# A change to a kernel

A Trainium2 kernel in Tile for eight cores. Each change is traced through the code before it is run; then its result is given, and at the end why.

## The inputs

From the reference program:

~~~python
kernel_name = 'mk_audio_tower_d1_tok_audfeat768_r4_43c7cb'
~~~

The reference program's inputs, by name, type and shape, before any split over the cores:

~~~text
x: bfloat16 [64, 256, 192]
L0_tok_gamma: bfloat16 [192]
L0_tok_beta: bfloat16 [192]
L0_tok_w: bfloat16 [192]
L0_tok_b: bfloat16 [1]
L0_attn_w_key: bfloat16 [512, 192]
L0_attn_w_value: bfloat16 [512, 192]
L0_attn_w_query: bfloat16 [512, 192]
L0_attn_w_gate: bfloat16 [8, 192]
L0_attn_w_out: bfloat16 [192, 512]
L0_ffn_gate_w: bfloat16 [192, 16]
L0_ffn_gate_b: bfloat16 [16]
L0_ffn_bias: bfloat16 [16]
L0_ffn_Wu: bfloat16 [16, 192, 128]
L0_ffn_bu: bfloat16 [16, 128]
L0_ffn_Wg: bfloat16 [16, 192, 128]
L0_ffn_bg: bfloat16 [16, 128]
L0_ffn_Wd: bfloat16 [16, 128, 192]
L0_ffn_bd: bfloat16 [16, 192]
L0_ffn_sWu: bfloat16 [192, 128]
L0_ffn_sbu: bfloat16 [128]
L0_ffn_sWg: bfloat16 [192, 128]
L0_ffn_sbg: bfloat16 [128]
L0_ffn_sWd: bfloat16 [128, 192]
L0_ffn_sbd: bfloat16 [192]
~~~

## The kernel

This version passes the check below. Lines that stand in the diff are not repeated here, as marked.

~~~python
import contextlib
import ml_dtypes
import numpy as np
import concourse.bass as bass
import concourse.tile as tile
from concourse import mybir
F32 = mybir.dt.float32
I32 = mybir.dt.int32
BF = mybir.dt.bfloat16
ALU = mybir.AluOpType
ACTF = mybir.ActivationFunctionType
# ... lines 12 to 17 stand in the diff
EPS = 1e-5
TINY = -1e-30
NC_ = 6
QC = 4 * S
LAST = S - 160
TN = [128] * 5 + [4 * LAST]
NG = 6
def input_shard_spec():
    return {}
def _consts():
    p = np.arange(128)
    s = p % 32
    t32 = np.tile(np.arange(32), 4)
    t19 = np.tile(np.arange(LAST), 4)
    hi = np.zeros((128, D))
    hi[np.arange(64), 128 + np.arange(64)] = 1
    hi[64 + np.arange(64), np.arange(64)] = 1
    mask = np.zeros((128, 204))
    mask[:, :128] = np.where(t32[None, :] > s[:, None], DECAY ** t32[None, :], 0.0)
    mask[:, 128:] = np.where(t19[None, :] > s[:, None], DECAY ** t19[None, :], 0.0)
    j = np.arange(256)
    thr = [np.where(j[None, :] < (128 * t + p)[:, None], TINY, 0.0) for t in range(2)]
    hb = [("eye", np.eye(128)), ("thr0", thr[0]), ("thr1", thr[1]),
          ("iota", np.broadcast_to(np.arange(D)[None, :], (128, D)))]
    h2 = [("ihi", hi), ("d32", np.broadcast_to(DECAY ** t32[None, :], (128, 128))),
          ("d19", np.broadcast_to(DECAY ** t19[None, :], (128, 4 * LAST)))]
    f = [("mask", mask), ("cg", np.stack([DECAY ** (-(32.0 * c + s) - 1.0) for c in range(NC_)], 1))]
    out = []
    for group, dt in ((hb, ml_dtypes.bfloat16), (h2, ml_dtypes.bfloat16), (f, np.float32)):
        off, cols = {}, 0
        for name, a in group:
            off[name] = (cols, cols + a.shape[1])
            cols += a.shape[1]
        out.append((np.concatenate([a for _, a in group], 1).astype(dt), off))
    code = np.ascontiguousarray(np.broadcast_to((15 - np.arange(E, dtype=np.int32))[None, :], (128, E)))
    return out, code
def kernel(tc: tile.TileContext, ins: dict, outs: list) -> None:
    nc = tc.nc
    V = nc.vector
    A = nc.scalar
    G = nc.gpsimd
    T = nc.tensor
    out = outs[0][:, :, :]
    ins = {k: v[tuple(slice(None) for _ in v.shape)] for k, v in ins.items()}
    x = ins["x"]
    ((c1, o1), (c2, o2), (c3, o3)), code = _consts()
    c1_d = nc.inline_tensor(c1, name="c1_d")
    c2_d = nc.inline_tensor(c2, name="c2_d")
    c3_d = nc.inline_tensor(c3, name="c3_d")
    code_d = nc.inline_tensor(code, name="code_d")
    wt_d = nc.dram_tensor("wt_d", [NG, E, 256], BF)
    with contextlib.ExitStack() as es:
        P1 = es.enter_context(tc.sbuf_pool(name="p1", bufs=1))
        W2 = es.enter_context(tc.sbuf_pool(name="w2", bufs=2))
        W3 = es.enter_context(tc.sbuf_pool(name="w3", bufs=3))
        W4 = es.enter_context(tc.sbuf_pool(name="w4", bufs=4))
        PS = es.enter_context(tc.psum_pool(name="ps", bufs=1))
        def ps(tag, bufs, shape=(128, 512), dt=F32):
            return PS.tile(list(shape), dt, tag=tag, bufs=bufs, name=tag)
        def misc(shape=(128, 512), dt=F32):
            return ps("misc", 2, shape, dt)
        def ubank(shape=(128, 512), dt=F32):
            return ps("u", 2, shape, dt)
        def gbank(shape=(128, 512), dt=F32):
            return ps("g", 2, shape, dt)
        def ybank(shape=(128, 2, D), dt=F32):
            return ps("y", 2, shape, dt)
        x0 = P1.tile([128, 1, 2, 2 * D], BF, name="x0")
        xs = P1.tile([128, NB, 2, 2 * D], BF, name="xs")
        k1 = P1.tile([128, c1.shape[1]], BF, name="k1")
        k2 = P1.tile([128, c2.shape[1]], BF, name="k2")
        k3 = P1.tile([128, c3.shape[1]], F32, name="k3")
        cod = P1.tile([128, E], I32, name="cod")
        C1 = lambda n: k1[:, o1[n][0]:o1[n][1]]
        C2 = lambda n: k2[:, o2[n][0]:o2[n][1]]
        C3 = lambda n: k3[:, o3[n][0]:o3[n][1]]
        eye = C1("eye")
        gb_ = P1.tile([128, 3, D], BF, name="gb_")
        tb = P1.tile([128, 1], BF, name="tb")
        wk = P1.tile([128, 4, D], BF, name="wk")
        wv = P1.tile([128, 4, D], BF, name="wv")
        wq = P1.tile([128, 4, D], BF, name="wq")
        wo = P1.tile([128, 2, 512], BF, name="wo")
        wgr = P1.tile([8, 256], BF, name="wgr")
        NE = E + 1
        wul = P1.tile([128, NE, HID], BF, name="wul")
        wgl = P1.tile([128, NE, HID], BF, name="wgl")
        whi = P1.tile([128, NE, HID], BF, name="whi")
        wd = P1.tile([128, NE, D], BF, name="wd")
        brow = P1.tile([64, HID], BF, name="brow")
        bdt = P1.tile([128, D], BF, name="bdt")
        gwl = P1.tile([128, 2, E], BF, name="gwl")
        gbb = P1.tile([128, 2, E], BF, name="gbb")
        pid = nc.sync.partition_id()
        q = nc.sync
        dmy = P1.tile([128, 1], F32, name="dmy")
        V.memset(dmy[:], 0.0)
        A.activation(out=dmy[:], in_=dmy[:], func=ACTF.Silu)
        def bcast(nm, n=D):
            return ins[nm].unsqueeze(0).to_broadcast([128, n])
        def load_x(b):
            q.dma_start(out=xs[:, b:b + 2, :, D:2 * D].rearrange("p b t d -> p (b t) d"),
                        in_=x[bass.ds(pid * NB + b, 2)].rearrange("b (t p) d -> p (b t) d", t=2))
        q.dma_start(out=x0[:, 0, :, D:2 * D], in_=x[0].rearrange("(t p) d -> p t d", t=2))
        q.dma_start(out=gb_[:, 0], in_=bcast("L0_tok_gamma"))
        q.dma_start(out=gb_[:, 1], in_=bcast("L0_tok_w"))
        q.dma_start(out=k1[:], in_=c1_d[:, :])
        q.dma_start(out=wk[:], in_=ins["L0_attn_w_key"].rearrange("(a p) d -> p a d", p=128))
        q.dma_start(out=wv[:], in_=ins["L0_attn_w_value"].rearrange("(a p) d -> p a d", p=128))
        load_x(0)
        load_x(2)
        q.dma_start(out=wq[:], in_=ins["L0_attn_w_query"].rearrange("(a p) d -> p a d", p=128))
        q.dma_start(out=wo[:, 0], in_=ins["L0_attn_w_out"][0:128])
        q.dma_start(out=wo[0:64, 1], in_=ins["L0_attn_w_out"][128:192])
        load_x(4)
        load_x(6)
        g = nc.gpsimd
        G.memset(wgr[:], 0.0)
# ... lines 136 to 159 stand in the diff
        q.dma_start(out=whi[64:128, E], in_=ins["L0_ffn_sWg"][128:192])
        q.dma_start(out=wd[:, E], in_=ins["L0_ffn_sWd"][:, :])
        for e0, e1 in ((0, 3), (3, E)):
            q.dma_start(out=wul[:, e0:e1], in_=ins["L0_ffn_Wu"][e0:e1, 0:128].rearrange("e d h -> d e h"))
            q.dma_start(out=wgl[:, e0:e1], in_=ins["L0_ffn_Wg"][e0:e1, 0:128].rearrange("e d h -> d e h"))
            q.dma_start(out=whi[0:64, e0:e1], in_=ins["L0_ffn_Wu"][e0:e1, 128:192].rearrange("e d h -> d e h"))
            q.dma_start(out=whi[64:128, e0:e1], in_=ins["L0_ffn_Wg"][e0:e1, 128:192].rearrange("e d h -> d e h"))
            q.dma_start(out=wd[:, e0:e1], in_=ins["L0_ffn_Wd"][e0:e1].rearrange("e h d -> h e d"))
        gw = P1.tile([128, D], F32, name="gw")
# ... lines 169 to 194 stand in the diff
                    V.bn_stats(out=st[:, i], in_=xpart(xt, b0 + b, t))
                    V.bn_aggr(out=mv[:, i], in_=st[:, i])
# ... lines 197 to 227 stand in the diff
                T.transpose(t_[0:64, 1, a * 128:(a + 1) * 128], w[:, a, 128:192], eye)
# ... lines 229 to 234 stand in the diff
        T.transpose(wgT[:, 8:16], wgr[:, 128:256], eye[0:8, 0:8])
# ... lines 236 to 241 stand in the diff
            for a in range(2):
                aa = a2 * 2 + a
# ... lines 244 to 290 stand in the diff
                    h = hb * 4 + h4
                    r0 = 64 * (h % 2)
                    for i, (l, r) in enumerate([(kT0, wq), (vT0, woT)]):
                        T.matmul(kv[32 * h4:32 * h4 + 32, i * D:(i + 1) * D],
                                 lhsT=l[r0:r0 + 64, h // 2, 32 * c:32 * c + 32], rhs=r[r0:r0 + 64, h // 2],
# ... lines 296 to 301 stand in the diff
                    T.transpose(kt[:, hb, blk], Kg[:, c, hb, 128 * blk:128 * blk + 128], eye)
            A.activation(out=KT[:, c], in_=kt[:], func=ACTF.Copy, scale=float(DECAY ** (32 * c)))
            if c < NC_ - 1:
                for blk in range(2):
                    for hb in range(2):
# ... lines 307 to 312 stand in the diff
            xD = P1.tile([128, 2, QC], BF, name="xD%d" % qd)
            xTs[qd], xDs[qd] = xT, xD
            for k in range(3):
                pa = banks[0]()
# ... lines 317 to 323 stand in the diff
                if k < 2:
                    G.tensor_tensor(out=xD[:, k, 0:512].rearrange("p (c s) -> p c s", c=4),
                                    in0=xT[:, k, 0:512].rearrange("p (c s) -> p c s", c=4),
                                    in1=C2("d32").unsqueeze(1).to_broadcast([128, 4, 128]), op=ALU.mult)
                yield
                pb = banks[1]((128, QC - 512))
# ... lines 330 to 336 stand in the diff
                    G.tensor_tensor(out=xD[:, k, 512:640], in0=xT[:, k, 512:640], in1=C2("d32"), op=ALU.mult)
                    G.tensor_tensor(out=xD[:, k, 640:QC], in0=xT[:, k, 640:QC], in1=C2("d19"), op=ALU.mult)
                yield
        grp = {}
        def front(gi):
            qd, g3 = divmod(gi, 3)
            xT, xD = xTs[qd], xDs[qd]
            ns = [TN[2 * g3], TN[2 * g3 + 1]]
            last = ns[1] != 128
            h1 = W4.tile([128, 2, D], F32, name="h1")
            xtT = W4.tile([128, 2, 256], BF, name="xtT")
            wbf = W2.tile([128, 2, 128], BF, name="wbf")
            mv2 = W2.tile([128, 2, 2], F32, name="mv2")
            st2 = W2.tile([128, 2, 6], F32, name="st2")
            rst = W2.tile([128, 2], F32, name="rst")
            xt = W2.tile([128, 2, 256], BF, name="xt")
            G.memset(wbf[:], 0.0)
            G.memset(wbf[:, :, 16:17], 1.0)
            sp = misc((128, 2, 2, 128))
            for j in range(2):
                c = 2 * g3 + j
                for hb in range(2):
                    for blk in range(2):
                        T.matmul(sp[:, j, hb, 0:ns[j]], lhsT=KT[:, c, hb, blk], rhs=xT[:, blk, c * 128:c * 128 + ns[j]],
                                 start=(j == 0 and hb == 0 and blk == 0), stop=(blk == 1), skip_group_check=True)
            sT = W2.tile([128, 2, 2, 128], BF, name="sT")
            mk = C3("mask")
            if not last:
                V.tensor_tensor(out=sT[:].rearrange("p j h n -> p (j h) n"), in0=sp[:].rearrange("p j h n -> p (j h) n"),
                                in1=mk[:, 0:128].unsqueeze(1).to_broadcast([128, 4, 128]), op=ALU.mult)
            else:
                V.tensor_tensor(out=sT[:, 0], in0=sp[:, 0], in1=mk[:, 0:128].unsqueeze(1).to_broadcast([128, 2, 128]),
                                op=ALU.mult)
# ... lines 370 to 376 stand in the diff
                cs = slice(c * 128, c * 128 + n)
                o = hp[0:n, j]
                mm = [(hp[0:n, j, 0:128], xT[:, 0, cs], eye), (hp[0:n, j, 128:192], xT[:, 1, cs], C2("ihi")[:, 128:192]),
                      (hp[0:n, j, 0:64], xT[:, 1, cs], C2("ihi")[:, 0:64]), (hp[0:n, j, 64:192], xT[:, 2, cs], eye)]
                mm = [(hp[0:n, j], xT[:, 1, cs], C2("ihi")), mm[0], mm[3]]
                if c > 0:
                    mm += [(o, xD[:, blk, cs], Mb[:, c, blk]) for blk in range(2)]
                mm += [(o, sT[:, j, hb, 0:n], Vp[:, c, hb]) for hb in range(2)]
                for i, (o_, l, r) in enumerate(mm):
                    T.matmul(o_, lhsT=l, rhs=r, start=(i == 0 and j == 0), stop=(i == len(mm) - 1), skip_group_check=True)
            if last:
                V.memset(mv2[:], 1.0)
                G.memset(h1[:, 1], 0.0)
            for j in range(2):
                V.bn_stats(out=st2[0:ns[j], j], in_=hp[0:ns[j], j])
                V.bn_aggr(out=mv2[0:ns[j], j], in_=st2[0:ns[j], j])
            if last:
                A.copy(h1[:, 0], hp[:, 0])
                A.copy(h1[0:ns[1], 1], hp[0:ns[1], 1])
            else:
                A.copy(h1[:], hp[:])
            V.tensor_scalar(out=rst[:], in0=mv2[:, :, 1], scalar1=EPS, scalar2=None, op0=ALU.add)
            G.tensor_tensor(out=rst[:], in0=rst[:], in1=mhalf[:], op=ALU.pow)
            nm2 = W2.tile([128, 2], F32, name="nm2")
            V.scalar_tensor_tensor(out=nm2[:], in0=mv2[:, :, 0], scalar=-1.0, in1=rst[:], op0=ALU.mult, op1=ALU.mult)
            for j in range(2):
                A.activation(out=xt[:, j, 0:D], in_=h1[:, j], func=ACTF.Identity, scale=rst[:, j:j + 1],
# ... lines 404 to 417 stand in the diff
                for blk in range(2):
                    T.matmul(lgp[:, j], lhsT=xtT[:, blk, j * 128:(j + 1) * 128], rhs=gwl[:, blk],
                             start=(j == 0 and blk == 0), stop=(blk == 1), skip_group_check=True)
            lg = W2.tile([128, 2, E], F32, name="lg")
            bc = lambda a: a.unsqueeze(2).to_broadcast([128, 2, E])
            row = lambda a: a.unsqueeze(1).to_broadcast([128, 2, E])
            V.tensor_tensor(out=lg[:], in0=lgp[:], in1=row(gbb[:, 0]), op=ALU.add)
            r3 = W2.tile([128, 2], F32, name="r3")
            V.tensor_reduce(out=r3[:], in_=lg[:], axis=AX.X, op=ALU.max)
            V.tensor_tensor(out=lg[:], in0=lg[:], in1=bc(r3[:]), op=ALU.subtract)
            th = W2.tile([128, 2, E], F32, name="th")
            A.activation(out=th[:], in_=lg[:], func=ACTF.Tanh, scale=0.5)
            V.tensor_scalar(out=lg[:], in0=th[:], scalar1=-1.0, scalar2=1.0, op0=ALU.mult, op1=ALU.add)
            V.reciprocal(lg[:], lg[:])
            pr = W2.tile([128, 2, E], F32, name="pr")
            V.scalar_tensor_tensor(out=pr[:], in0=th[:], scalar=1.0, in1=lg[:], op0=ALU.add, op1=ALU.mult)
            V.tensor_reduce(out=r3[:], in_=pr[:], axis=AX.X, op=ALU.add)
            V.reciprocal(r3[:], r3[:])
            V.tensor_tensor(out=pr[:], in0=pr[:], in1=bc(r3[:]), op=ALU.mult)
            s_ = W2.tile([128, 2, E], F32, name="s_")
            V.tensor_tensor(out=s_[:], in0=pr[:], in1=row(bpos[:]), op=ALU.add)
            gs = W2.tile([128, 2, 8], F32, name="gs")
            s2 = s_[:].rearrange("p t (g k) -> p t g k", k=2)
            V.tensor_tensor(out=gs[:], in0=s2[:, :, :, 0], in1=s2[:, :, :, 1], op=ALU.add)
            crow = lambda n: cod[:, 16 - n:16].unsqueeze(1).to_broadcast([128, 2, n])
            V.scalar_tensor_tensor(out=gs[:].bitcast(I32), in0=gs[:].bitcast(I32), scalar=-16, in1=crow(8),
                                   op0=ALU.bitwise_and, op1=ALU.bitwise_or)
            V.scalar_tensor_tensor(out=s_[:].bitcast(I32), in0=s_[:].bitcast(I32), scalar=-16, in1=crow(16),
                                   op0=ALU.bitwise_and, op1=ALU.bitwise_or)
            m8 = W2.tile([128, 2, 8], F32, name="m8")
            for j in range(2):
                V.max(out=m8[:, j], in_=gs[:, j])
            V.tensor_tensor(out=gs[:], in0=gs[:], in1=m8[:, :, 3:4].to_broadcast([128, 2, 8]), op=ALU.is_ge)
            V.tensor_tensor(out=s2, in0=s2, in1=gs[:].unsqueeze(3).to_broadcast([128, 2, 8, 2]), op=ALU.mult)
            n8 = W2.tile([128, 2, 8], F32, name="n8")
            for j in range(2):
                V.max(out=n8[:, j], in_=s_[:, j])
# ... lines 455 to 474 stand in the diff
        PAIRS = [(E, 0)] + [(e, e + 1) for e in range(1, 15, 2)] + [(15,)]
        def up(gi, pair):
            d = grp[gi]
            xtT = d["xtT"]
            gn = sum(d["ns"])
            U = ubank((128, 2, 256))
            Gt = gbank((128, 2, 256))
            for i, e in enumerate(pair):
                T.matmul(U[:, i, 0:gn], lhsT=wul[:, e], rhs=xtT[:, 0, 0:gn], start=(i == 0), stop=False,
                         skip_group_check=True)
                T.matmul(Gt[:, i, 0:gn], lhsT=wgl[:, e], rhs=xtT[:, 0, 0:gn], start=(i == 0), stop=False,
                         skip_group_check=True)
            for i, e in enumerate(pair):
                T.matmul(U[:, i, 0:gn], lhsT=whi[0:64, e], rhs=xtT[0:64, 1, 0:gn], start=False, stop=True,
                         skip_group_check=True)
                T.matmul(Gt[:, i, 0:gn], lhsT=whi[64:128, e], rhs=xtT[64:128, 1, 0:gn], start=False, stop=True,
                         skip_group_check=True)
            su = W3.tile([128, 2, 256], BF, name="su")
            act = W3.tile([128, 2, 256], BF, name="act")
            for i, e in enumerate(pair):
                A.activation(out=su[:, i, 0:gn], in_=U[:, i, 0:gn], func=ACTF.Silu, bias=bias[:, e:e + 1])
            for i, e in enumerate(pair):
# ... lines 497 to 502 stand in the diff
                res = [(E, act[:, 0]), (0, aw[:, 1])]
            else:
                k = len(pair)
                G.tensor_tensor(out=aw[:, 0:k, 0:gn], in0=act[:, 0:k, 0:gn], in1=d["wb"][:, pair[0]:pair[0] + k, 0:gn],
                                op=ALU.mult)
                res = [(e, aw[:, i]) for i, e in enumerate(pair)]
            return res
        def down(gi, first, res, final):
            d = grp[gi]
            ns = d["ns"]
            if first:
                d["y"] = ybank()
                for j in range(2):
                    T.matmul(d["y"][0:ns[j], j], lhsT=d["wT"][:, j * 128:j * 128 + ns[j]], rhs=bdt[:], start=(j == 0),
                             stop=False, skip_group_check=True)
            y = d["y"]
            for e, a in res:
                for j in range(2):
                    T.matmul(y[0:ns[j], j], lhsT=a[:, j * 128:j * 128 + ns[j]], rhs=wd[:, e], start=False,
                             stop=final, skip_group_check=True)
            if final:
                yo = W2.tile([128, 2, D], BF, name="yo")
                if d["last"]:
                    G.memset(yo[:, 1], 0.0)
                    for j in range(2):
                        V.tensor_tensor(out=yo[0:ns[j], j], in0=y[0:ns[j], j], in1=d["h1"][0:ns[j], j], op=ALU.add)
                else:
                    V.tensor_tensor(out=yo[:], in0=y[:], in1=d["h1"][:], op=ALU.add)
                ev = evs[gi]
                inc = cc.remote_dma_broadcast_einops(ev[:], yo[:].rearrange("p a d -> p (a d)"), remote_sem=cc.sems[gi],
                                                     repeat="R p f -> S p R f")
                cc.wait_inc(cc.sems[gi], inc or 16, acquire=[ev[:]])
        def store(gi):
            if gi < NG - 1:
                for _ in range(5):
                    yield
            ns, ev = grp[gi]["ns"], evs[gi]
            qd, g3 = divmod(gi, 3)
            for j in range(2):
                c = 2 * g3 + j
                n4 = ns[j] // 4
                for b4 in range(4):
                    nc.sync.dma_start(
                        out=out.rearrange("(r w) s d -> s w r d", r=8)[32 * c:32 * c + n4, qd * 4 + b4],
# ... lines 547 to 583 stand in the diff
~~~

## The check

Each version is built for the chip and then run in the instruction-level simulator with its race detector on. The run must end, and the outputs must be finite and agree with the reference within bounds. A version can fail by a data race, a semaphore race, a deadlock, NaN or inf, wrong values, a read of memory that it has not written, or a refusal by the build. The simulator fills memory that was never written with NaN and refuses most reads of bytes that still belong to an earlier tile. Tile gives a tile its slot at its first write; tiles of one tag take their slots in the order in which the code first writes them, while other ready work may be reordered; a deadlock over slots is found when the kernel is built.

## Change 1, to the kernel above

~~~diff
--- before.py
+++ after.py
@@ -12,6 +12,8 @@
 AX = mybir.AxisListType
 PE = mybir.EngineType.PE
 SP = mybir.EngineType.SP
+DVE = mybir.EngineType.DVE
+ACT = mybir.EngineType.Activation
 NB, D, S = 8, 192, 179
 NH, E, HID = 8, 16, 128
 DECAY = 0.95
@@ -136,24 +138,24 @@
         g.dma_start(out=gb_[:, 2], in_=bcast("L0_tok_beta"))
         g.dma_start(out=tb[:], in_=bcast("L0_tok_b", 1))
         g.dma_start(out=wgr[:, 0:D], in_=ins["L0_attn_w_gate"][:, :])
-        g.dma_start(out=k3[:], in_=c3_d[:, :])
-        g.dma_start(out=k2[:], in_=c2_d[:, :])
         mhalf = P1.tile([128, 2], F32, name="mhalf")
-        V.memset(mhalf[:], -0.5)
-        V.memset(bdt[:], 0.0)
-        V.memset(gwl[:], 0.0)
-        V.memset(brow[:], 0.0)
+        G.memset(mhalf[:], -0.5)
+        G.memset(bdt[:], 0.0)
+        G.memset(gwl[:], 0.0)
+        G.memset(brow[:], 0.0)
+        q.dma_start(out=k3[:], in_=c3_d[:, :])
+        q.dma_start(out=k2[:], in_=c2_d[:, :])
         q.dma_start(out=gwl[:, 0], in_=ins["L0_ffn_gate_w"][0:128])
         q.dma_start(out=gwl[0:64, 1], in_=ins["L0_ffn_gate_w"][128:192])
         q.dma_start(out=gbb[:, 0], in_=bcast("L0_ffn_gate_b", E))
         q.dma_start(out=gbb[:, 1], in_=bcast("L0_ffn_bias", E))
         q.dma_start(out=cod[:], in_=code_d[:, :])
-        g.dma_start(out=brow[0:16], in_=ins["L0_ffn_bu"][:, :])
-        g.dma_start(out=brow[16:17], in_=ins["L0_ffn_sbu"].unsqueeze(0))
-        g.dma_start(out=brow[32:48], in_=ins["L0_ffn_bg"][:, :])
-        g.dma_start(out=brow[48:49], in_=ins["L0_ffn_sbg"].unsqueeze(0))
-        g.dma_start(out=bdt[0:16], in_=ins["L0_ffn_bd"][:, :])
-        g.dma_start(out=bdt[16:17], in_=ins["L0_ffn_sbd"].unsqueeze(0))
+        q.dma_start(out=brow[0:16], in_=ins["L0_ffn_bu"][:, :])
+        q.dma_start(out=brow[16:17], in_=ins["L0_ffn_sbu"].unsqueeze(0))
+        q.dma_start(out=brow[32:48], in_=ins["L0_ffn_bg"][:, :])
+        q.dma_start(out=brow[48:49], in_=ins["L0_ffn_sbg"].unsqueeze(0))
+        q.dma_start(out=bdt[0:16], in_=ins["L0_ffn_bd"][:, :])
+        q.dma_start(out=bdt[16:17], in_=ins["L0_ffn_sbd"].unsqueeze(0))
         q.dma_start(out=wul[:, E], in_=ins["L0_ffn_sWu"][0:128])
         q.dma_start(out=wgl[:, E], in_=ins["L0_ffn_sWg"][0:128])
         q.dma_start(out=whi[0:64, E], in_=ins["L0_ffn_sWu"][128:192])
@@ -169,26 +171,23 @@
         cst = P1.tile([128, 1], F32, name="cst")
         junk0 = P1.tile([128, D], F32, name="junk0")
         eyef = P1.tile([128, 128], F32, name="eyef")
-        V.tensor_tensor(out=gw[:], in0=gb_[:, 0], in1=gb_[:, 1], op=ALU.mult)
-        V.scalar_tensor_tensor(out=junk0[:], in0=gb_[:, 2], scalar=1.0, in1=gb_[:, 1], op0=ALU.mult, op1=ALU.mult,
-                               accum_out=cst[:])
-        V.tensor_tensor(out=cst[:], in0=cst[:], in1=tb[:], op=ALU.add)
-        V.tensor_copy(eyef[:], eye)
         def lnpart(xt, b, t):
             return xt[:, b, t, 0:D]
         def xpart(xt, b, t):
             return xt[:, b, t, D:2 * D]
         def blk3(xt, b, t, k):
             return xt[:, b, t, 128 * k:128 * k + 128]
-        def stats(xt, b0, nb, nm, pool_oh):
+        def stats(xt, b0, nb, nm, oh_eng):
             n2 = nb * 2
             st = P1.tile([128, n2, 6], F32, name=nm + "st")
             mv = P1.tile([128, n2, 2], F32, name=nm + "mv")
             dc = P1.tile([128, n2], F32, name=nm + "dc")
             rs = P1.tile([128, n2], F32, name=nm + "rs")
+            nmr = P1.tile([128, n2], F32, name=nm + "nmr")
             sc = P1.tile([128, n2], F32, name=nm + "sc")
             rk = P1.tile([128, n2], F32, name=nm + "rk")
             oh = P1.tile([128, nb, 2, D], BF, name=nm + "oh")
+            ohs[nm] = oh
             for b in range(nb):
                 for t in range(2):
                     i = b * 2 + t
@@ -197,31 +196,57 @@
                     j = W2.tile([128, D], BF, name="junk")
                     V.scalar_tensor_tensor(out=j[:], in0=xpart(xt, b0 + b, t), scalar=mv[:, i, 0:1], in1=gw[:],
                                            op0=ALU.subtract, op1=ALU.mult, accum_out=dc[:, i:i + 1])
-            V.tensor_scalar(out=rs[:], in0=mv[:, :, 1], scalar1=EPS, scalar2=None, op0=ALU.add)
-            G.tensor_tensor(out=rs[:], in0=rs[:], in1=mhalf[:, 0:1].to_broadcast([128, n2]), op=ALU.pow)
-            nmr = P1.tile([128, n2], F32, name=nm + "nmr")
-            V.scalar_tensor_tensor(out=nmr[:], in0=mv[:, :, 0], scalar=-1.0, in1=rs[:], op0=ALU.mult, op1=ALU.mult)
+                    if i == n2 - 1:
+                        V.tensor_scalar(out=rs[:], in0=mv[:, :, 1], scalar1=EPS, scalar2=None, op0=ALU.add)
+                        G.tensor_tensor(out=rs[:], in0=rs[:], in1=mhalf[:, 0:1].to_broadcast([128, n2]), op=ALU.pow)
+                    yield
             V.tensor_tensor(out=sc[:], in0=dc[:], in1=rs[:], op=ALU.mult)
             V.tensor_scalar(out=sc[:], in0=sc[:], scalar1=cst[:], scalar2=None, op0=ALU.add)
-            for b in range(nb):
+            V.scalar_tensor_tensor(out=nmr[:], in0=mv[:, :, 0], scalar=-1.0, in1=rs[:], op0=ALU.mult, op1=ALU.mult)
+            def spread(b):
                 sb = (ubank if b % 2 else gbank)((128, 256))
                 for t in range(2):
                     i = b * 2 + t
                     T.matmul(sb[:, t * 128:(t + 1) * 128], lhsT=sc[:, i:i + 1].to_broadcast([128, 128]),
                              rhs=eyef[:], start=(t == 0), stop=True, skip_group_check=True)
+                    A.activation(out=lnpart(xt, b0 + b, t), in_=xpart(xt, b0 + b, t), func=ACTF.Identity,
+                                 scale=rs[:, i:i + 1], bias=nmr[:, i:i + 1])
+                return sb
+            sb = spread(0)
+            yield
+            for b in range(nb):
+                nx = spread(b + 1) if b + 1 < nb else None
                 for t in range(2):
                     i = b * 2 + t
-                    A.activation(out=lnpart(xt, b0 + b, t), in_=xpart(xt, b0 + b, t), func=ACTF.Identity,
-                                 scale=rs[:, i:i + 1], bias=nmr[:, i:i + 1])
                     j = W2.tile([128, 256], BF, name="junk2")
                     V.scalar_tensor_tensor(out=j[:], in0=sb[:], scalar=sc[:, i:i + 1], in1=C1("thr%d" % t),
                                            op0=ALU.subtract, op1=ALU.is_gt, accum_out=rk[:, i:i + 1])
-                    (G if pool_oh else V).tensor_scalar(out=oh[:, b, t], in0=C1("iota"), scalar1=rk[:, i:i + 1],
-                                                        scalar2=None, op0=ALU.is_equal)
-            return oh
-        oh0 = stats(x0, 0, 1, "z", False)
+                    oh_eng.tensor_scalar(out=oh[:, b, t], in0=C1("iota"), scalar1=rk[:, i:i + 1],
+                                         scalar2=None, op0=ALU.is_equal)
+                sb = nx
+                yield
+        ohs = {}
+        order = es.enter_context(contextlib.ExitStack())
+        order.enter_context(tc.manual_schedule(engines={PE, DVE, ACT, SP}))
+        wz = P1.tile([128, 256], BF, name="wz")
+        G.memset(wz[:], 0.0)
+        def warm(n):
+            t_ = misc((128, 256))
+            for _ in range(n):
+                T.matmul(t_[:], lhsT=wz[:, 0:128], rhs=wz[:], start=True, stop=True)
+        warm(24)
+        z = stats(x0, 0, 1, "z", V)
+        o = stats(xs, 0, 4, "o", V)
+        w_ = stats(xs, 4, 4, "w", G)
+        V.tensor_copy(eyef[:], eye)
+        V.tensor_tensor(out=gw[:], in0=gb_[:, 0], in1=gb_[:, 1], op=ALU.mult)
+        next(z)
+        next(z)
+        V.scalar_tensor_tensor(out=junk0[:], in0=gb_[:, 2], scalar=1.0, in1=gb_[:, 1], op0=ALU.mult, op1=ALU.mult,
+                               accum_out=cst[:])
+        V.tensor_tensor(out=cst[:], in0=cst[:], in1=tb[:], op=ALU.add)
         wT = {}
-        for nm, w in (("k", wk), ("v", wv)):
+        def turn(nm, w):
             t_ = ubank((128, 2, 512), BF)
             for a in range(4):
                 T.transpose(t_[:, 0, a * 128:(a + 1) * 128], w[:, a, 0:128], eye)
@@ -229,6 +254,9 @@
             wT[nm] = P1.tile([128, 2, 512], BF, name="wT" + nm)
             A.copy(wT[nm][:, 0], t_[:, 0])
             A.copy(wT[nm][0:64, 1], t_[0:64, 1])
+        turn("k", wk)
+        next(z)
+        turn("v", wv)
         wgT = misc((128, 16), BF)
         wgs = P1.tile([128, 16], BF, name="wgs")
         T.transpose(wgT[:, 0:8], wgr[:, 0:128], eye[0:8, 0:8])
@@ -236,6 +264,17 @@
         A.copy(wgs[:], wgT[:])
         wge = P1.tile([128, 16, 64], BF, name="wge")
         G.tensor_copy(wge[:], wgs[:].unsqueeze(2).to_broadcast([128, 16, 64]))
+        next(o)
+        next(z)
+        lnT0 = P1.tile([128, 2, D], BF, name="lnT0")
+        tp = misc((128, 2, D))
+        for blk in range(2):
+            for t in range(2):
+                T.matmul(tp[:, blk], lhsT=blk3(x0, 0, t, blk), rhs=ohs["z"][:, 0, t], start=(t == 0), stop=(t == 1),
+                         skip_group_check=True)
+        V.memset(lnT0[:, :, S:D], 0.0)
+        next(o)
+        V.tensor_copy(lnT0[:, :, 0:S], tp[:, :, 0:S])
         woT = P1.tile([128, 4, D], BF, name="woT")
         for a2 in range(2):
             t_ = misc((128, 2, 256), BF)
@@ -244,47 +283,36 @@
                 T.transpose(t_[:, a, 0:128], wo[:, 0, aa * 128:(aa + 1) * 128], eye)
                 T.transpose(t_[:, a, 128:192], wo[0:64, 1, aa * 128:(aa + 1) * 128], eye[0:64, 0:64])
             A.activation(out=woT[:, 2 * a2:2 * a2 + 2], in_=t_[:, :, 0:D], func=ACTF.Copy, scale=0.05)
-        lnT0 = P1.tile([128, 2, D], BF, name="lnT0")
-        tp = misc((128, 2, D))
-        for blk in range(2):
-            for t in range(2):
-                T.matmul(tp[:, blk], lhsT=blk3(x0, 0, t, blk), rhs=oh0[:, 0, t], start=(t == 0), stop=(t == 1),
-                         skip_group_check=True)
-        V.memset(lnT0[:, :, S:D], 0.0)
-        V.tensor_copy(lnT0[:, :, 0:S], tp[:, :, 0:S])
         kT0 = P1.tile([128, 4, D], BF, name="kT0")
         vT0 = P1.tile([128, 4, D], BF, name="vT0")
         kb = [slice(0, 128), slice(0, 64)]
         for a in range(4):
             kv = ubank((128, 2, D))
             zz = gbank((128, D))
+            for blk in range(2):
+                T.matmul(zz[:], lhsT=wge[kb[blk], 8 * blk + 2 * a:8 * blk + 2 * a + 2].rearrange("p a c -> p (a c)"),
+                         rhs=lnT0[kb[blk], blk], start=(blk == 0), stop=(blk == 1))
             for i, nm in enumerate("kv"):
                 for blk in range(2):
                     T.matmul(kv[:, i], lhsT=wT[nm][kb[blk], blk, a * 128:(a + 1) * 128], rhs=lnT0[kb[blk], blk],
                              start=(i == 0 and blk == 0), stop=(blk == 1), skip_group_check=True)
-            for blk in range(2):
-                T.matmul(zz[:], lhsT=wge[kb[blk], 8 * blk + 2 * a:8 * blk + 2 * a + 2].rearrange("p a c -> p (a c)"), rhs=lnT0[kb[blk], blk], start=(blk == 0), stop=(blk == 1))
             th = W2.tile([128, D], F32, name="th0")
             A.activation(out=th[:], in_=zz[:], func=ACTF.Tanh, scale=0.5)
             A.copy(kT0[:, a], kv[:, 0])
+            next(o)
             V.scalar_tensor_tensor(out=vT0[:, a], in0=th[:], scalar=1.0, in1=kv[:, 1], op0=ALU.add, op1=ALU.mult)
-        oh = [None, None]
-        oh[0] = stats(xs, 0, 4, "o", False)
-        bT = misc((128, 64), BF)
-        T.transpose(bT[:], brow[:], eye[0:64, 0:64])
+        next(o)
+        next(o)
         bias = P1.tile([128, 64], F32, name="bias")
-        A.copy(bias[:], bT[:])
         bmin = P1.tile([128, 1], F32, name="bmin")
-        V.tensor_reduce(out=bmin[:], in_=gbb[:, 1], axis=AX.X, op=ALU.min)
         bpos = P1.tile([128, E], F32, name="bpos")
-        V.tensor_scalar(out=bpos[:], in0=gbb[:, 1], scalar1=bmin[:], scalar2=None, op0=ALU.subtract)
         Kg = P1.tile([128, NC_, 2, 256], BF, name="Kg")
         Vp = P1.tile([128, NC_, 2, D], BF, name="Vp")
         KT = P1.tile([128, NC_, 2, 2, 128], BF, name="KT")
         Mb = P1.tile([128, NC_, 2, D], BF, name="Mb")
         G.memset(Kg[:, :, :, D:256], 0.0)
         mps = ybank()
-        for c in range(NC_):
+        def chunk(c):
             for hb in range(2):
                 kv = (ubank if hb else gbank)((128, 2 * D))
                 for h4 in range(4):
@@ -296,6 +324,7 @@
                                  start=(i == 0), stop=(i == 1), tile_position=(r0, 32 * h4), skip_group_check=True)
                 A.activation(out=Kg[:, c, hb, 0:D], in_=kv[:, 0:D], func=ACTF.Copy, scale=C3("cg")[:, c:c + 1])
                 V.tensor_copy(Vp[:, c, hb], kv[:, D:2 * D])
+            yield
             kt = misc((128, 2, 2, 128), BF)
             for hb in range(2):
                 for blk in range(2):
@@ -307,6 +336,7 @@
                         T.matmul(mps[:, blk], lhsT=Kg[:, c, hb, 128 * blk:128 * blk + 128], rhs=Vp[:, c, hb],
                                  start=(c == 0 and hb == 0 and blk == 0), stop=(hb == 1), skip_group_check=True)
                 A.activation(out=Mb[:, c + 1], in_=mps[:], func=ACTF.Copy, scale=float(DECAY ** (32 * (c + 1))))
+            yield
         xTs, xDs = {}, {}
         def gather(qd, banks):
             xT = P1.tile([128, 3, QC], BF, name="xT%d" % qd)
@@ -317,7 +347,7 @@
                 for b4 in range(4):
                     for t in range(2):
                         o = pa[:].rearrange("p (c b s) -> p c b s", c=4, b=4)[:, :, b4]
-                        r = oh[qd][:, b4, t, 0:128].rearrange("p (c s) -> p c s", c=4)
+                        r = ohs['ow'[qd]][:, b4, t, 0:128].rearrange("p (c s) -> p c s", c=4)
                         T.matmul(o, lhsT=blk3(xs, qd * 4 + b4, t, k), rhs=r, start=(b4 == 0 and t == 0), stop=(t == 1),
                                  skip_group_check=True)
                 V.tensor_copy(xT[:, k, 0:512], pa[:])
@@ -330,7 +360,7 @@
                 for b4 in range(4):
                     for (a0, n0, n1) in ((b4 * 32, 128, 160), (128 + b4 * LAST, 160, S)):
                         for t in range(2):
-                            T.matmul(pb[:, a0:a0 + n1 - n0], lhsT=blk3(xs, qd * 4 + b4, t, k), rhs=oh[qd][:, b4, t, n0:n1],
+                            T.matmul(pb[:, a0:a0 + n1 - n0], lhsT=blk3(xs, qd * 4 + b4, t, k), rhs=ohs['ow'[qd]][:, b4, t, n0:n1],
                                      start=(b4 == 0 and t == 0 and n0 == 128), stop=(t == 1), skip_group_check=True)
                 A.copy(xT[:, k, 512:QC], pb[:])
                 if k < 2:
@@ -370,7 +400,6 @@
                 V.tensor_tensor(out=sT[:, 1, :, 0:ns[1]], in0=sp[:, 1, :, 0:ns[1]],
                                 in1=mk[:, 128:128 + ns[1]].unsqueeze(1).to_broadcast([128, 2, ns[1]]), op=ALU.mult)
             yield
-            yield
             hp = misc((128, 2, D))
             for j in range(2):
                 c, n = 2 * g3 + j, ns[j]
@@ -404,14 +433,12 @@
                              bias=nm2[:, j:j + 1])
             G.tensor_copy(xt[:, :, D:256], xt[:, :, 128:D])
             yield
-            yield
-            yield
             tp2 = misc((128, 2, 256), BF)
             for j in range(2):
                 for blk in range(2):
                     T.transpose(tp2[:, blk, j * 128:(j + 1) * 128], xt[:, j, 128 * blk:128 * blk + 128], eye)
             A.copy(xtT[:], tp2[:])
-            yield
+            grp[gi] = dict(h1=h1, xtT=xtT, ns=ns, last=last)
             yield
             lgp = misc((128, 2, E))
             for j in range(2):
@@ -455,20 +482,18 @@
             V.tensor_tensor(out=s_[:], in0=s_[:], in1=n8[:, :, 3:4].to_broadcast([128, 2, E]), op=ALU.is_ge)
             V.scalar_tensor_tensor(out=wbf[:, :, 0:E], in0=s_[:], scalar=2.5, in1=pr[:], op0=ALU.mult, op1=ALU.mult)
             yield
-            yield
-            yield
-            yield
             wTt = W3.tile([128, 256], BF, name="wTt")
             wtp = misc((128, 2, 128), BF)
             for j in range(2):
                 T.transpose(wtp[:, j], wbf[:, j], eye)
             A.copy(wTt[:], wtp[:].rearrange("p a b -> p (a b)"))
             wb = W3.tile([128, E, 256], BF, name="wb")
-            nc.sync.dma_start(out=wt_d[gi], in_=wTt[0:E, :])
-            grp[gi] = dict(h1=h1, xtT=xtT, wT=wTt, wb=wb, ns=ns, last=last)
-            yield
-            yield
-            nc.sync.dma_start(out=wb[:], in_=wt_d[gi].unsqueeze(0).to_broadcast([128, E, 256]))
+            if gi:
+                nc.sync.dma_start(out=wt_d[gi], in_=wTt[0:E, :])
+            grp[gi].update(wT=wTt, wb=wb)
+            yield
+            if gi:
+                nc.sync.dma_start(out=wb[:], in_=wt_d[gi].unsqueeze(0).to_broadcast([128, E, 256]))
             yield
         evs = [P1.tile([128, 8, 2 * D], BF, name="ev%d" % i) for i in range(NG)]
         cc = es.enter_context(tc.collective(replica_groups=[list(range(8))], shared_outs=[e_[:] for e_ in evs], sems=NG))
@@ -497,6 +522,13 @@
                 V.scalar_tensor_tensor(out=act[:, i, 0:gn], in0=Gt[:, i, 0:gn], scalar=bias[:, 32 + e:33 + e],
                                        in1=su[:, i, 0:gn], op0=ALU.add, op1=ALU.mult)
             aw = W3.tile([128, 2, 256], BF, name="aw")
+            if gi == 0:
+                bk = misc((128, 2, 256))
+                es_ = [e for e in pair if e < E]
+                for i, e in enumerate(es_):
+                    T.matmul(bk[:, i], lhsT=eye[:, e:e + 1].to_broadcast([128, 128]), rhs=d["wT"][:], start=(i == 0),
+                             stop=True, skip_group_check=True)
+                A.copy(d["wb"][:, es_[0]:es_[0] + len(es_)], bk[:, 0:len(es_)])
             res = []
             if pair[0] == E:
                 G.tensor_tensor(out=aw[:, 1, 0:gn], in0=act[:, 1, 0:gn], in1=d["wb"][:, 0, 0:gn], op=ALU.mult)
@@ -547,37 +579,52 @@
                         in_=ev[b4 * n4:(b4 + 1) * n4, :, j * D:(j + 1) * D])
                     if b4 % 2 == 1:
                         yield
-        for _ in gather(0, (ubank, gbank)):
-            pass
-        with tc.manual_schedule(engines={PE}):
-            f0, f1 = front(0), front(1)
-            live = [f0, f1]
-            while live:
-                for f in list(live):
-                    if next(f, StopIteration) is StopIteration:
-                        live.remove(f)
-        oh[1] = stats(xs, 4, 4, "w", True)
+        def step(*gens):
+            for g_ in gens:
+                next(g_, None)
+        ck = [chunk(c) for c in range(NC_)]
+        step(ck[0], o, ck[0], ck[1], o, ck[1], o, o)
+        bT = misc((128, 64), BF)
+        T.transpose(bT[:], brow[:], eye[0:64, 0:64])
+        A.copy(bias[:], bT[:])
+        V.tensor_reduce(out=bmin[:], in_=gbb[:, 1], axis=AX.X, op=ALU.min)
+        V.tensor_scalar(out=bpos[:], in0=gbb[:, 1], scalar1=bmin[:], scalar2=None, op0=ALU.subtract)
+        g0, g1 = gather(0, (ubank, gbank)), gather(1, (misc, misc))
+        step(ck[2], g0, g0, g0, g0, ck[2], g0, g0)
+        F = [front(i) for i in range(NG)]
+        step(F[0], w_, ck[3], w_, ck[3], F[0], w_, F[1], w_, ck[4], w_, w_, F[0], ck[4], F[1], ck[5], w_, F[0], w_,
+             ck[5], w_, F[1], w_, w_, F[0], F[1], w_, w_)
+        order.close()
         with tc.manual_schedule(engines={PE, SP}):
-            bg = [gather(1, (misc, misc)), front(2)]
+            at = {}
+            def plan(slot, g_):
+                at.setdefault(slot, []).append(g_)
+            plan(2, F[1])
+            plan(4, F[1])
+            for i, sl in enumerate((0, 2, 5, 7, 12, 13)):
+                plan(sl, F[2])
+            for sl in (1, 2, 3, 4, 5, 6):
+                plan(sl, g1)
+            for i in range(3, NG):
+                for off in (0, 2, 5, 7, 15, 16):
+                    plan(9 * (i - 2) - 2 + off, F[i])
             pend = []
+            stores = []
             def finish():
                 a = pend.pop(0)
                 down(*a)
                 if a[3]:
-                    bg.append(store(a[0]))
+                    stores.append(store(a[0]))
             for gi in range(NG):
-                if gi + 2 < NG and gi > 0:
-                    bg.append(front(gi + 2))
                 for p, pair in enumerate(PAIRS):
                     res = up(gi, pair)
                     pend.append((gi, p == 0, res, p == len(PAIRS) - 1))
-                    for f in list(bg):
-                        if next(f, StopIteration) is StopIteration:
-                            bg.remove(f)
+                    step(*at.get(9 * gi + p, []))
+                    step(*stores)
                     if len(pend) > 2:
                         finish()
             while pend:
                 finish()
-            for f in bg:
+            for f in stores:
                 for _ in f:
                     pass
~~~

### Trace

1. Hunks in order.
- Engine names DVE and ACT are added.
- The memsets of `mhalf`, `bdt`, `gwl` and `brow` move to G; `k3`, `k2`, `brow` and `bdt` loads move to queue `q`.
- `stats` becomes a generator (tags u, g, junk, junk2; tiles `st`, `mv`, `dc`, `rs`, `nmr`, `sc`, `rk`, `oh`), with results in `ohs`.
- `order` opens a manual schedule for PE, DVE, ACT and SP. `wz` and `warm(24)` use a misc bank.
- `turn`, `lnT0` and the `kv`/`zz` loop are interleaved with `next(z)` and `next(o)`.
- `chunk` becomes a generator with two yields.
- `gather` reads `ohs['ow'[qd]]`.
- `front` loses yields; `grp[gi]` is filled in two parts; group 0 skips the `wt_d` round trip.
- `up` builds `wb` for `gi == 0` through a misc bank `bk`.
- The driver becomes `step(...)` and the slot table `at`.

2. Moved loads. `G.memset(brow[:], 0.0)` precedes `q.dma_start(out=brow[0:16], ...)` in the code, on another engine. Could the DMA land first? Both touch the same tile, and Tile tracks write-after-write and generates the semaphores, so the DMA waits. `bdt` and `gwl` are alike. `k2` and `k3` have one writer each, before `C3("cg")` and `C2(...)` are used.

3. `warm`. `wz` is [128,256] BF, zeroed by G before the matmuls read it. The result is [128,256] F32, 1 KiB, in one misc bank, with `start=True` each time and no reader. The tile is released after its last access, so misc (2 slots) is not held.

4. PSUM total: misc 2 + u 2 + g 2 + y 2 = 8 banks, unchanged. `turn` allocates (128,2,512) BF, 2 KiB per partition, exactly one bank. `bk` at (128,2,256) F32 is also 2 KiB. These fit.

5. Generator length of `stats`. The `yield` after `if i == n2 - 1:` stands inside the `t` loop, so there is one yield per (b, t), or 2·nb in all. Then comes `sb = spread(0)` with one yield, then one yield per b. The total is 3·nb + 1, so nb=1 needs 4 calls and nb=4 needs 13.

6. `z` (nb=1). The calls are `next(z)` twice, one after `turn("k", wk)`, and one before `lnT0`: 4. Call 3 computes `sc` and the spread. `cst`, `gw` and `eyef` are written by then, `cst` between calls 2 and 3. Call 4 writes `oh[:, 0, 0]` and `oh[:, 0, 1]`. The `tp` matmuls read `ohs["z"][:, 0, t]` after it. This is complete.

7. `w_` (nb=4). The long `step(F[0], w_, ck[3], w_, ...)` names `w_` at these places: after F[0], two around ck[3] and F[0] (calls 2 and 3), after F[1] (4), after ck[4] (5, 6), after ck[5] (7), after F[0] (8), after ck[5] (9), after F[1] (10, 11), and at the end (12, 13). That is 13, complete. `gather(1)` starts at slot 1 of the later loop, after all of them.

8. `o` (nb=4). One call before `next(z)`, one after `V.memset(lnT0[:, :, S:D], 0.0)`: 2. One in each of the four trips of `for a in range(4)`: 6. Two more follow the loop: 8. Those are i = 0..7, and call 8 issues `rs`. Then `step(ck[0], o, ck[0], ck[1], o, ck[1], o, o)` names `o` four times: 12.
- Call 9: `sc`, `nmr`, `spread(0)`.
- Call 10: `spread(1)`, one-hot for b=0.
- Call 11: `spread(2)`, one-hot for b=1.
- Call 12: `spread(3)`, one-hot for b=2.
- Call 13, the one-hot for b=3, is needed by step 5. Is it made elsewhere?

9. The later calls are `step(ck[2], g0, g0, g0, g0, ck[2], g0, g0)`, the long step with F, `w_` and ck, `step(*at.get(9 * gi + p, []))`, whose table holds only F[1], F[2], g1 and F[3..5], and `step(*stores)`, which holds only `store` generators. No `o` occurs. The `o` inside `front` and `gather` is a local access pattern. So the last trip never runs, and `oh[:, 3, t]` of tile "ooh" has no writer; `oh_eng.tensor_scalar(out=oh[:, b, t], ...)` is its only writing line, and no memset covers the tile.

10. Reader: `gather(0, ...)` runs next, with `for b4 in range(4)` and `r = ohs['ow'[qd]][:, b4, t, 0:128]`. At b4=3 the matmul takes `oh[:, 3, 0, 0:128]` as its moving operand; the second half takes `[3, t, 128:160]` and `[160:179]`. `oh` lives in P1 with one buffer under its own name, so its bytes are its own and were never written. The previous version ran the whole loop inside `stats`, b=3 included.

11. Does a build failure come first? The u and g slots around `o` need checking. `spread(0)` takes u; ck[1] takes one g and one u; `spread(1)` takes g; `spread(2)` takes u after sb0's reads in call 10; `spread(3)` takes g. The bank of `spread(3)` has no reader but is released after its last write. Each u or g tile is consumed by DVE or ACT lines that precede the next need in order. No cycle appears.

12. `front` has six yields left. F[0] is stepped 5 times, through `wTt`; its sixth part contains only the guarded DMA, so `wT` and `wb` are registered before `up(0, ...)`. F[1] has 4 steps plus slots 2 and 4, making 6. F[2] uses 0, 2, 5, 7, 12, 13. F[3] starts at slot 7, after g1's six steps in slots 1 to 6, and ends at 23, before `up(3)` at 27; F[5] ends at 41, before 45.

13. `chunk`: F[0] needs chunks 0 and 1, both finished in the earlier step. F[1] starts after both calls of ck[3]; F[2] starts after ck[5]. `Mb[3]` comes from ck[2]. These orders hold.

14. `bk`: `lhsT=eye[:, e:e + 1].to_broadcast([128, 128])` selects row e of `wT`, so `wb` row e equals the DMA broadcast it replaces. The `A.copy` from PSUM to SBUF is legal, and each pair fills its own rows before its multiply.

15. Weighing. The missing thirteenth call is certain on every schedule, because it is in the Python trace. The first consequence is the PE reading `oh[:, 3, :]` unwritten in `gather(0)`; NaN in `xT0` and the output would follow from the same read. The forecast is a failure by a read of memory that was never written.

Verdict before the run: it reads memory that it has not written, or goes out of bounds (chance of passing: 3 in 100).

### Result

The version read memory that it had not written, or went out of bounds.

~~~text
concourse.bass_interp.WorkerFailure: Worker process crashed during simulation: 1 (exit code 1), 2 (exit code 1), 3 (exit code 1), 4 (exit code 1), 5 (exit code 1), 6 (exit code 1), 7 (exit code 1), 8 (exit code 1)
Worker 1 raised RuntimeError: Attempt to read data for sbuf tensor ooh_286 (id: 55) accessed memory that's uninitialized
(The other workers' errors are in this exception's `raised`, and on stderr.)
~~~

## Trying a fix

Steps 8 to 10 found this fault. The message's `ooh_286` is the "ooh" one-hot tile, left unwritten at b=3 by the twelfth and last call of `o`. A repair must supply call 13 before `gather(0)`; the end of the `ck[0]`/`ck[1]` step does so.

~~~diff
--- before.py
+++ after.py
@@ -584,5 +584,5 @@
                 next(g_, None)
         ck = [chunk(c) for c in range(NC_)]
-        step(ck[0], o, ck[0], ck[1], o, ck[1], o, o)
+        step(ck[0], o, ck[0], ck[1], o, ck[1], o, o, o)
         bT = misc((128, 64), BF)
         T.transpose(bT[:], brow[:], eye[0:64, 0:64])
~~~

The thirteenth call compares the bank of `spread(3)` and writes both one-hots of b=3 before `g0` reads them. It allocates no PSUM bank, and its matmuls precede it in PE order, so no slot cycle arises. The counts of `z` (4) and `w_` (13) already match. The remaining risk is a second fault hidden so far: the `bk` path of group 0, the slot table, or the stores in SP's fixed order. Chance of passing: 85 in 100.

The patched version passed the check.

The run confirms that the thirteenth call closes the refused read and that nothing behind it fails the check; the patched version was not run on a chip. It cures the fault by tracing the missing writes, and gives up no part of the change. Putting `o` before the first `g0` in the next `step` would serve as well. The `bk` path, the slot table and the stores passed together; no run tested them alone.

## Why change 1 failed

The deciding rule comes from the code's own call count: a generator traces only as far as it is advanced, and `next(g_, None)` neither drains it nor reports work left over. Before the change `stats` was a plain function, so its whole last loop was traced before any reader.

A chip would give wrong values: nothing in the code fills those bytes, so the fourth batch of the first four would be gathered through leftover SBUF data.

The trace in hindsight. The forecast was right. Steps 5, 8, 9 and 10 decided it.

Step 11 has the tags of `spread` the wrong way round: `sb = (ubank if b % 2 else gbank)((128, 256))` gives g to `spread(0)` and `spread(2)`, and u to `spread(1)` and `spread(3)`. Its conclusion stands: the message comes from the simulation, so the build had found no deadlock over slots.

Recounts agree: `z` 4 of 4, `w_` 13 of 13, F[0] five steps, F[1] four plus two slots. The patched version bears out what steps 2, 4, 12 and 14 concluded, as far as the check reaches, since those lines stand in it unchanged.

To carry over. When straight code becomes a generator advanced by hand, count its yields for the real loop bounds against every `next` and `step` before its first consumer.
